# A change to a kernel

A Trainium2 kernel in raw Bass. Each change is traced through the code before it is run; then its result is given, and at the end why.

## The inputs

From the reference program:

~~~python
kernel_name = 'mk_seq_preln_d4_jaxref_r8_04e8bd'
~~~

The reference program's inputs, by name, type and shape:

~~~text
L0_attn_x: float32 [16, 256, 128]
L0_attn_Wq: float32 [128, 1024]
L0_attn_Wk: float32 [128, 1024]
L0_attn_Wv: float32 [128, 1024]
L0_attn_Wo: float32 [1024, 128]
L0_attn_W_feat: float32 [64, 128]
L0_ffn_W1: float32 [512, 128]
L0_ffn_W2: float32 [128, 512]
L0_ffn_ln_g: float32 [128]
L0_ffn_ln_b: float32 [128]
L0_ffn_router_W: float32 [64, 128]
L0_ffn_router_b: float32 [64]
L0_ffn_raw_U: float32 [64, 128]
L0_ffn_raw_V: float32 [64, 128]
L0_ffn_gamma: float32 [1, 1, 128]
L1_attn_w_q: float32 [128, 1024]
L1_attn_w_kv: float32 [128, 2048]
L1_attn_w_out: float32 [1024, 128]
L1_attn_b_out: float32 [128]
L1_attn_scale: float32 [1, 16, 1, 1]
L1_ffn_kernel: float32 [128, 128]
L1_ffn_bias: float32 [128]
L1_ffn_a: float32 [128, 16]
L1_ffn_b: float32 [16, 128]
L2_attn_Win: float32 [128, 512]
L2_attn_bin: float32 [512]
L2_attn_Wx: float32 [256, 40]
L2_attn_bx: float32 [40]
L2_attn_Wdt: float32 [8, 256]
L2_attn_bdt: float32 [256]
L2_attn_A_log: float32 [256, 16]
L2_attn_Dp: float32 [256]
L2_attn_Wout: float32 [256, 128]
L2_attn_bout: float32 [128]
L2_ffn_Wg: float32 [128, 8]
L2_ffn_bg: float32 [8]
L2_ffn_W1: float32 [8, 128, 512]
L2_ffn_b1: float32 [8, 512]
L2_ffn_W2: float32 [8, 512, 128]
L2_ffn_b2: float32 [8, 128]
L2_ffn_gamma: float32 [128]
L2_ffn_beta: float32 [128]
L3_attn_Wq: float32 [128, 128]
L3_attn_Wk: float32 [128, 128]
L3_attn_Wv: float32 [128, 128]
L3_attn_Wo: float32 [128, 128]
L3_attn_delta: float32 [128]
L3_attn_G1: float32 [128, 64]
L3_attn_G2: float32 [64, 128]
L3_attn_norm_w: float32 [128]
L3_ffn_Wqkv: float32 [6, 128, 3072]
L3_ffn_q_scale: float32 [6, 64]
L3_ffn_k_scale: float32 [6, 64]
L3_ffn_Wo: float32 [6, 1024, 128]
L3_ffn_ln_g: float32 [6, 128]
L3_ffn_ln_b: float32 [6, 128]
L3_ffn_W1: float32 [6, 128, 682]
L3_ffn_b1: float32 [6, 682]
L3_ffn_W2: float32 [6, 341, 128]
L3_ffn_b2: float32 [6, 128]
~~~

## The kernel

This version passes the check below. Parts that the changes do not touch are left out, as marked.

~~~python
from contextlib import ExitStack
import numpy as np
import concourse.bass as bass
from concourse import mybir
ALU = mybir.AluOpType
ACT = mybir.ActivationFunctionType
AX_X = mybir.AxisListType.X
F32 = mybir.dt.float32
U32 = mybir.dt.uint32
BF16 = mybir.dt.bfloat16
P = 128
BATCH, SEQ, D = 16, 256, 128
TILES = BATCH * SEQ // P
GT = 4
GN = GT * P
GROUPS = TILES // GT
GB = GN // SEQ
ST = SEQ // P
H, HD = 16, 64
PAIRS = H // 2
# ... lines 21 to 23 left out
DEPTH, WINDOW = 6, 32
MLP = D * 4 * 2 // 3
MLP_CHUNKS = [(lo, min(P, MLP - lo)) for lo in range(0, MLP, P)]
EXP_LN = "natural_log_exp_and_others"
KEYS0, CAUSAL = SEQ, SEQ + P
def signals(nc, ctx, names):
    return [ctx.enter_context(nc.semaphore(n)) for n in names.split()]
def restart(nc, sems):
    numbers = sorted(s.num for s in sems)
    starts = [n for n in numbers if n - 1 not in numbers]
    ends = [n + 1 for n in numbers if n + 1 not in numbers]
    for a, b in zip(starts, ends):
# ... lines 36 to 41 stand in the diff
        self.ident, self.bank = consts["ident"], bank
        self.stats, self.moments = sb("ln_stats_t", [P, GT, 6]), sb("ln_moments_t", [P, GT, 2])
        self.var, self.log, self.rstd = sb("ln_var_t", [P, GT]), sb("ln_log_t", [P, GT]), sb("ln_rstd_t", [P, GT])
        self.xn, self.xnT = room or (sb("ln_xn", [P, GT, D]), sb("ln_xnT", [P, GN]))
        self.sems = signals(nc, ctx, "ln_stats ln_moments ln_var ln_log ln_rstd ln_normed ln_turned ln_ready".replace("ln_", name + "_"))
# ... lines 47 to 52 stand in the diff
        for t in range(GT):
# ... lines 54 to 71 stand in the diff
            pe.transpose(self.bank[:, t * P:(t + 1) * P], self.xn[:, t, :], self.ident).then_inc(self.turned, 1)
def favor_attention(nc, x, banks, consts, w):
    EPS = 1e-6 * NF
    with ExitStack() as ctx:
        sb = lambda n, s: ctx.enter_context(nc.sbuf_tensor("favor_" + n, s, F32))
        ln = LayerNorm(nc, ctx, consts, banks[:, 7, :], "favor_ln")
        qs, ks = sb("qs", [P, 2, GN]), sb("ks", [P, 2, GN])
        qf, kf = sb("qf", [P, 2, GN]), sb("kf", [P, 2, GN])
        scores = sb("scores", [P, 2, GB, CAUSAL])
        v1 = sb("v1", [P, GT, H, HD + 1])
        den, rden = sb("den", [P, 2, GT]), sb("rden", [P, 2, GT])
        y, yT = sb("y", [P, 2, GT, D]), sb("yT", [P, PAIRS, GN])
        sems = signals(nc, ctx, "projected squared copied featured exped scored masked summed den_ready "
                                "rden_ready head_done v_projected v_copied y_turned y_copied out_ready added")
        (projected, squared, copied, featured, exped, scored, masked, summed, den_ready, rden_ready, head_done,
         v_projected, v_copied, y_turned, y_copied, out_ready, added) = sems
        sems = ln.sems + sems
        with nc.Block() as block:
            @block.sync
            def _(sp):
                sp.wait_ge(w["loaded"], w["total"])
# ... lines 93 to 98 left out
        with nc.Fori(0, GROUPS) as g:
            xg = x[:, bass.ds(g * GT, GT), :]
            with nc.Block() as block:
                @block.tensor
                def _(pe):
                    ln.tensor(pe)
                    pe.wait_ge(ln.ready, 1)
# ... lines 106 to 126 left out
                    def score(h):
# ... lines 128 to 130 left out
                        for b in range(GB):
# ... lines 132 to 136 left out
                            pe.matmul(banks[:, 4 + b, SEQ:CAUSAL], kf[:, h % 2, c + P:c + SEQ],
                                      qf[:, h % 2, c + P:c + SEQ], start=True, stop=True).then_inc(scored, 1)
# ... lines 139 to 205 left out
                def _(dve):
                    ln.vector(dve, xg)
                    def copy(h):
                        for n, s in enumerate((qs, ks)):
                            dve.wait_ge(projected, 2 * h + n + 1)
                            if h >= 2:
                                dve.wait_ge(featured, 2 * (h - 2) + n + 1)
                            dve.tensor_copy(s[0:HD, h % 2, :], banks[0:HD, n, :]).then_inc(copied, 1)
# ... lines 214 to 218 left out
                            dve.tensor_tensor(scores[:, h % 2, b, :], banks[:, 4 + b, 0:CAUSAL], consts["causal"],
                                              ALU.mult).then_inc(masked, 1)
                    def normalize(h):
                        dve.wait_ge(summed, h + 1)
                        out = banks[:, 6, 0:GT * (HD + 1)].rearrange("p (t e) -> p t e", e=HD + 1)
                        dve.tensor_scalar(den[:, h % 2, :], out[:, :, HD], EPS, None, ALU.add).then_inc(den_ready, 1)
                        dve.wait_ge(den_ready, h + 1)
                        dve.reciprocal(rden[:, h % 2, :], den[:, h % 2, :]).then_inc(rden_ready, 1)
                        dve.wait_ge(rden_ready, h + 1)
                        if h >= 4:
                            dve.wait_ge(y_turned, h // 2 - 1)
                        dve.tensor_tensor(y[:, h // 2 % 2, :, h % 2 * HD:(h % 2 + 1) * HD], out[:, :, 0:HD],
                                          spread(rden[:, h % 2, :], HD), ALU.mult)\
                            .then_inc(head_done, 1)
# ... lines 233 to 243 left out
def router_ffn(nc, x, banks, consts, w):
    DFF, NB, TOP, TAU, EPS = 512, 64, 8, 10.0, 1e-6
    CH = DFF // P
    with ExitStack() as ctx:
        sb = lambda n, s: ctx.enter_context(nc.sbuf_tensor("router_" + n, s, F32))
        ln = LayerNorm(nc, ctx, consts, banks[:, 2, :], "router_ln")
        ln2 = LayerNorm(nc, ctx, consts, banks[:, 3, :], "router_ln2")
        unT, vg = sb("unT", [P, NB]), sb("vg", [NB, D])
        rows, sq, ss, root = sb("unit_rows", [NB, 2, D]), sb("unit_sq", [NB, 2, D]), sb("unit_ss", [NB, 2]), sb("unit_root", [NB, 2])
# ... lines 253 to 256 left out
        steps, turned, read = signals(nc, ctx, "unit_steps unit_turned unit_read")
        sems = signals(nc, ctx, "widened gelu_done logits clipped exped alpha_ready top_ready left_ready phi_ready "
                                "total_ready tanh_ready eps_added coef_part coef_ready latent picked_part picked_ready "
                                "picked_turned picked_copied out_ready added")
# ... lines 261 to 263 left out
        sems = ln.sems + ln2.sems + [steps, turned, read] + sems
# ... lines 265 to 296 left out
        with nc.Fori(0, GROUPS) as g:
            xg = x[:, bass.ds(g * GT, GT), :]
# ... lines 299 to 387 left out
def cosine_attention(nc, x, banks, consts, w):
    HALF = INNER // 2
    UP = 2.0 ** 32
    with ExitStack() as ctx:
        sb = lambda n, s: ctx.enter_context(nc.sbuf_tensor("cosine_" + n, s, F32))
        ln = LayerNorm(nc, ctx, consts, banks[:, 7, :], "cosine_ln")
# ... lines 394 to 402 left out
        yT = lambda j: raw[:, 0, :, j * P:(j + 1) * P]
        sems = signals(nc, ctx, "projected squared copied reduced clamped logged rooted scaled unit_v unit_g qk_turned "
                                "qk_copied scored exped summed rden_ready head_done v_copied y_turned y_copied "
                                "out_ready added peak_ready npeak_ready")
# ... lines 407 to 409 left out
        sems = ln.sems + sems
# ... lines 411 to 427 left out
        with nc.Fori(0, GROUPS) as g:
            xg = x[:, bass.ds(g * GT, GT), :]
            with nc.Block() as block:
                @block.tensor
                def _(pe):
# ... lines 433 to 457 left out
                    def score(h):
# ... lines 459 to 463 left out
                        lo = HD * (h % 2)
# ... lines 465 to 508 left out
                def _(act):
# ... lines 510 to 532 left out
                    def exp(h):
                        for b in range(GB):
# ... lines 535 to 537 left out
                            act.activation(probs[:, h % 2, b, :], banks[:, 2 * (h % 2) + b, :], ACT.Exp,
                                           bias=npeak[:, h:h + 1], scale=peak[:, h:h + 1]).then_inc(exped, 1)
# ... lines 540 to 552 left out
                def _(dve):
# ... lines 554 to 590 left out
                    dve.tensor_tensor(xg, xg, banks[:, 4, :].rearrange("p (t d) -> p t d", d=D), ALU.add)\
                        .then_inc(added, 1)
            restart(nc, sems)
def int4_linear(nc, x, banks, consts, w):
    RANK, QMAX = 16, 7.0
    ROUND = 1.5 * 2.0 ** 23
    with ExitStack() as ctx:
        sb = lambda n, s: ctx.enter_context(nc.sbuf_tensor("int4_" + n, s, F32))
        ln = LayerNorm(nc, ctx, consts, banks[:, 2, :], "int4_ln")
        rowmax, allmax, step, rstep = sb("rowmax", [P, 1]), sb("allmax", [P, 1]), sb("step", [P, 1]), sb("rstep", [P, 1])
        wq, low = sb("wq", [P, D]), sb("low", [RANK, GN])
        quant, quant_max = signals(nc, ctx, "quant_steps quant_max")
        sems = signals(nc, ctx, "low_ready low_copied out_ready added")
        low_ready, low_copied, out_ready, added = sems
        sems = ln.sems + [quant, quant_max] + sems
        with nc.Block() as block:
            @block.sync
            def _(sp):
                sp.wait_ge(w["loaded"], w["total"])
        with nc.Block() as block:
            @block.vector
            def _(dve):
                dve.tensor_reduce(rowmax[:], w["kernel"][:], AX_X, ALU.max, apply_absolute_value=True).then_inc(quant, 1)
                dve.wait_ge(quant_max, 1)
                dve.tensor_scalar(step[:], allmax[:], 1.0 / QMAX, None, ALU.mult).then_inc(quant, 1)
                dve.wait_ge(quant, 2)
                dve.reciprocal(rstep[:], step[:]).then_inc(quant, 1)
# ... lines 618 to 626 left out
                dve.tensor_scalar(wq[:], wq[:], step[:], None, ALU.mult).then_inc(quant, 1)
            @block.gpsimd
            def _(pool):
                pool.wait_ge(quant, 1)
                pool.partition_all_reduce(allmax[:], rowmax[:], P, bass.bass_isa.ReduceOp.max).then_inc(quant_max, 1)
# ... lines 632 to 635 left out
        with nc.Fori(0, GROUPS) as g:
            xg = x[:, bass.ds(g * GT, GT), :]
            with nc.Block() as block:
                @block.tensor
                def _(pe):
                    ln.tensor(pe)
                    pe.wait_ge(ln.ready, 1)
                    pe.matmul(banks[0:RANK, 0, :], w["a"][:], ln.xnT[:], start=True, stop=True).then_inc(low_ready, 1)
# ... lines 644 to 649 left out
                    last.then_inc(out_ready, 1)
                @block.scalar
                def _(act):
                    ln.scalar(act)
                    act.wait_ge(low_ready, 1)
                    act.copy(low[:], banks[0:RANK, 0, :]).then_inc(low_copied, 1)
                @block.vector
                def _(dve):
                    ln.vector(dve, xg)
                    dve.wait_ge(out_ready, 1)
                    dve.tensor_tensor(xg, xg, banks[:, 1, :].rearrange("p (t d) -> p t d", d=D), ALU.add)\
                        .then_inc(added, 1)
            restart(nc, sems)
def state_space(nc, x, banks, consts, w):
    INNER_D, NS, RANK = 256, 16, 8
# ... lines 665 to 694 stand in the diff
                act.preload_act_table_set(EXP_LN)
                act.activation(a_neg[:], w["A_log"][:], ACT.Exp).then_inc(prep, 1)
            @block.vector
# ... lines 698 to 848 stand in the diff
    with ExitStack() as ctx:
        sb = lambda n, s, d=F32: ctx.enter_context(nc.sbuf_tensor("experts_" + n, s, d))
        ln = LayerNorm(nc, ctx, consts, banks[:, 7, :], "experts_ln")
        ln2 = LayerNorm(nc, ctx, consts, banks[:, 7, :], "experts_ln2")
        hT = sb("hT", [P, 2, CH, GN])
        peak, z, mass, rmass, prob = sb("peak", [P, GT]), sb("z", [P, GT, E]), sb("mass", [P, GT]), sb("rmass", [P, GT]), sb("prob", [P, GT, E])
        top, place, placef = sb("top", [P, GT, 8]), sb("place", [P, GT, 8], U32), sb("placef", [P, GT, 8])
        pair, rpair, share = sb("pair", [P, GT]), sb("rpair", [P, GT]), sb("share", [P, GT, TOP])
        part, weight, weightT = sb("part", [P, TOP, GT, E]), sb("weight", [P, GT, E]), sb("weightT", [E, GN])
        acc = sb("acc", [P, GT, D])
        sems = signals(nc, ctx, "logits peak_ready centred exped mass_ready rmass_ready prob_ready top_ready placed "
                                "place_copied pair_sum pair_eps rpair_ready share_ready parted weighted w_turned "
                                "w_copied bias_ready acc_ready widened gelu_done narrowed taken scaled_out shifted added")
        (logits, peak_ready, centred, exped, mass_ready, rmass_ready, prob_ready, top_ready, placed, place_copied,
         pair_sum, pair_eps, rpair_ready, share_ready, parted, weighted, w_turned, w_copied, bias_ready, acc_ready,
         widened, gelu_done, narrowed, taken, scaled_out, shifted, added) = sems
        sems = ln.sems + ln2.sems + sems
        with nc.Block() as block:
            @block.sync
            def _(sp):
                sp.wait_ge(w["loaded"], w["total"])
        with nc.Fori(0, GROUPS) as g:
            xg = x[:, bass.ds(g * GT, GT), :]
            with nc.Block() as block:
                @block.tensor
                def _(pe):
                    ln.tensor(pe)
                    pe.wait_ge(ln.ready, 1)
# ... lines 877 to 881 left out
                    def widen(e):
                        for c in range(CH):
# ... lines 884 to 886 left out
                            pe.matmul(banks[:, n % 2, :], w["W1"][:, e, c * P:(c + 1) * P], ln.xnT[:], start=True,
                                      stop=True).then_inc(widened, 1)
# ... lines 889 to 914 left out
                def _(act):
# ... lines 916 to 918 left out
                    act.activation(z[:], z[:], ACT.Exp).then_inc(exped, 1)
                    for n in range(E * CH):
                        e, c = n // CH, n % CH
                        act.wait_ge(widened, n + 1)
# ... lines 923 to 929 left out
                def _(dve):
                    ln.vector(dve, xg)
                    dve.wait_ge(logits, 1)
                    lo = banks[:, 2, 0:GT * E].rearrange("p (t e) -> p t e", e=E)
# ... lines 934 to 961 left out
                            dve.tensor_scalar(part[:, r, t, :], consts["count"], placef[:, t, r:r + 1],
                                              share[:, t, r:r + 1], ALU.is_equal, ALU.mult).then_inc(parted, 1)
# ... lines 964 to 989 left out
def gated_recurrence(nc, x, banks, consts, w):
    HEADS, HW, CHUNK, EPS = 2, 64, 64, 1e-5
    NC = GN // CHUNK
    SC = NC // GB
    with ExitStack() as ctx:
        sb = lambda n, s: ctx.enter_context(nc.sbuf_tensor("hgrn_" + n, s, F32))
        ln = LayerNorm(nc, ctx, consts, banks[:, 7, :], "hgrn_ln")
        ndelta = sb("ndelta", [P, 1])
        q, k, z, mag, logf, G = (sb("" + n, [P, GN]) for n in ("q", "k", "z", "mag", "logf", "G"))
# ... lines 999 to 1002 left out
        kv, S = sb("kv", [P, NC, D]), sb("S", [P, NC, D])
        o, osq, ms, lms, rms = sb("o", [CHUNK, NC, D]), sb("osq", [CHUNK, NC, D]), sb("ms", [CHUNK, NC * HEADS]), sb("lms", [CHUNK, NC * HEADS]), sb("rms", [CHUNK, NC * HEADS])
        oT = sb("oT", [P, GN])
        prep = signals(nc, ctx, "prep")[0]
        sems = signals(nc, ctx, "projected q_silu k_sigmoid z_biased low_copied v_ready v_copied gates gate_ready "
                                "mag_ready mag_exp mag_log logf_ready G_ready eG_ready enG_ready q_ready k_ready "
                                "keys_turned keys_copied att_ready att_masked kv_ready kv_scaled S_ready o_ready "
                                "o_gated o_squared ms_ready ms_eps ms_log rms_ready o_normed o_turned oT_ready "
                                "out_ready added")
# ... lines 1012 to 1015 left out
        sems = ln.sems + [prep] + sems
# ... lines 1017 to 1026 left out
                dve.tensor_scalar(ndelta[:], w["delta"][:], -1.0, None, ALU.mult)
        with nc.Fori(0, GROUPS) as g:
            xg = x[:, bass.ds(g * GT, GT), :]
            with nc.Block() as block:
# ... lines 1031 to 1112 left out
                def _(dve):
                    ln.vector(dve, xg)
                    dve.wait_ge(projected, 1)
                    dve.tensor_scalar(z[:], banks[:, 0, :], w["delta"][:], None, ALU.add).then_inc(z_biased, 1)
# ... lines 1117 to 1124 left out
                    dve.tensor_tensor_scan(G[:], consts["inside"], logf[:], 0.0, ALU.mult, ALU.add).then_inc(G_ready, 1)
# ... lines 1126 to 1138 left out
                    into = lambda c: (S[:, c + 1, :] if c % SC == 0 else kv[:, c, :])
# ... lines 1140 to 1170 left out
    last = pe.matmul(half[:, 1::ST, :], consts["carry"], y[:, 0::ST, D // 2:], start=False, stop=True)
# ... lines 1172 to 1177 left out
def local_step(nc, y, banks, consts, w, loaded, tables, tmp, sems, heads_of, make_of, mlp_of, parity,
# ... lines 1179 to 1184 left out
    CH = len(MLP_CHUNKS)
# ... lines 1186 to 1189 left out
     v_copied, o_turned, o_copied, out_ready, added, tabled, peaked) = attention
    (mlp_shifted, mlp_low_half, mlp_high_half, stats_done, moments_done, var_done, log_done, rstd_done, normed,
     ln_turned, ln_ready, gated, gate_taken, gelu_done, widened, hidden, biased, mlp_out_ready, joined) = mlp
# ... lines 1193 to 1197 left out
    ms, xn, xnT = tmp["mlp_ys"], tmp["mlp_xn"], tmp["mlp_xnT"]
    gate = hT = tmp["gate"]
# ... lines 1200 to 1205 left out
    A, B, M = make_of is not None, heads_of is not None, mlp_of is not None
# ... lines 1207 to 1224 left out
        n, rest = divmod(i - first, every)
        if rest == 0 and 0 <= n < units:
            do(n)
    with nc.Block() as block:
# ... lines 1229 to 1344 left out
        def _(act):
# ... lines 1346 to 1402 left out
            def gelu(_):
                full = sum(m == P for _, m in MLP_CHUNKS)
                rest = MLP_CHUNKS[-1][1]
# ... lines 1406 to 1430 left out
        def _(pool):
            if A and new_tables:
                pool.wait_ge(tabled, 3)
            for k in range(QK if A else 0):
# ... lines 1435 to 1438 left out
                for r in range(2):
                    lo, other = slice(32 * r, 32 * r + 32), slice(32 - 32 * r, 64 - 32 * r)
# ... lines 1441 to 1448 left out
        def _(dve):
# ... lines 1450 to 1484 left out
            def normalize(h):
                dve.wait_ge(summed, h + 1)
                out = banks[:, V_BANK, 0:GT * (HD + 1)].rearrange("p (t e) -> p t e", e=HD + 1)
                dve.reciprocal(rden[:, h % 2, :], out[:, :, HD]).then_inc(rden_ready, 1)
                dve.wait_ge(rden_ready, h + 1)
                if h >= 4:
                    dve.wait_ge(o_turned, h // 2 - 1)
                dve.tensor_tensor(o[:, h // 2 % 2, :, h % 2 * HD:(h % 2 + 1) * HD], out[:, :, 0:HD],
                                  spread(rden[:, h % 2, :], HD), ALU.mult).then_inc(head_done, 1)
# ... lines 1494 to 1558 left out
def local_layers(nc, x, banks, consts, t, out):
    f = "L3_ffn_"
    y = x
    with ExitStack() as ctx:
        sb = lambda n, s: ctx.enter_context(nc.sbuf_tensor("local_" + n, s, F32))
# ... lines 1564 to 1581 left out
        with ExitStack() as inner:
# ... lines 1583 to 1603 left out
            with nc.Fori(0, GROUPS) as g:
                xg = x[:, bass.ds(g * GT, GT), :]
# ... lines 1606 to 1615 left out
        def moves(layer):
# ... lines 1617 to 1624 left out
            rest = MLP_CHUNKS[-1][1]
# ... lines 1626 to 1644 left out
        with ExitStack() as inner:
            sems = signals(nc, inner, ATTENTION_SIGNALS), signals(nc, inner, MLP_SIGNALS)
            step = lambda *args, **more: local_step(nc, y, banks, consts, lw, loaded, tables, tmp, sems, *args, **more)
# ... lines 1648 to 1667 left out
        with nc.Block() as block:
            @block.sync
            def _(sp):
                sp.dma_start(back, residual).then_inc(returned, 16)
# ... lines 1672 to 1676 left out
class Weights:
    def __init__(self, nc, ctx, t, stage, prefix):
        self.nc, self.ctx, self.t, self.prefix, self.stage = nc, ctx, t, prefix, stage
        self.moves, self.tiles = [], {"loaded": signals(nc, ctx, stage + "_loaded")[0]}
    def add(self, name, shape, source):
        tile = self.ctx.enter_context(self.nc.sbuf_tensor(f"{self.stage}_w_{name}", shape, F32))
        self.tiles[name] = tile
# ... lines 1684 to 1686 left out
    def load(self, sp):
        for tile, source in self.moves:
            sp.dma_start(tile, source).then_inc(self.tiles["loaded"], 16)
def weights(nc, ctx, t):
    row = lambda a: a.rearrange("(o n) -> o n", o=1)
# ... lines 1692 to 1727 left out
    mamba = Weights(nc, ctx, t, "mamba", f)
    mamba.add("Win", [P, 512], t[f + "Win"])
    mamba.add("bin", [P, 4], t[f + "binT"])
    mamba.add("Wdp", [P, 2, 8], t[f + "Wx"].rearrange("(c p) n -> p c n", p=P)[:, :, 0:8])
    mamba.add("Wbc", [P, 2, 192], t[f + "Wbc"].rearrange("(c p) n -> p c n", p=P))
    mamba.add("bdp", [8, 1], column(t[f + "bx"][0:8]))
    mamba.add("bbc", [96, 2], t[f + "bbc"])
    mamba.add("Wdt", [8, 256], t[f + "Wdt"])
    mamba.add("bdt", [P, 2], t[f + "bdtT"])
    mamba.add("A_log", [P, 2, 16], t[f + "A_log"].rearrange("(c p) n -> p c n", p=P))
# ... lines 1738 to 1743 stand in the diff
    experts.add("bg", [1, 8], row(t[f + "bg"]))
    experts.add("W1", [P, 8, 512], t[f + "W1"].rearrange("e d f -> d e f"))
    experts.add("b1", [P, 32], t[f + "b1T"])
    experts.add("W2", [P, 8, 4, D], t[f + "W2"].rearrange("e (c p) d -> p e c d", p=P))
    experts.add("b2", [8, D], t[f + "b2"])
    experts.add("gamma", [P, D], t[f + "gamma"].partition_broadcast(P))
    experts.add("beta", [P, D], t[f + "beta"].partition_broadcast(P))
    f = "L3_attn_"
    hgrn = Weights(nc, ctx, t, "hgrn", f)
    for n, m in (("Wq", D), ("Wk", D), ("Wv", D), ("G1", 64), ("Wo", D)):
        hgrn.add(n, [P, m], t[f + n])
    hgrn.add("G2", [64, D], t[f + "G2"])
    hgrn.add("delta", [P, 1], column(t[f + "delta"]))
    hgrn.add("norm_w", [P, 1], column(t[f + "norm_w"]))
    return {"favor": favor, "router": router, "cosine": cosine, "int4": int4, "mamba": mamba, "experts": experts,
            "hgrn": hgrn}
RUN = {"favor": favor_attention, "router": router_ffn, "cosine": cosine_attention, "int4": int4_linear,
       "mamba": state_space, "experts": expert_ffn, "hgrn": gated_recurrence}
def build(nc, t, out, stages):
    with ExitStack() as ctx:
        sb = lambda n, s, d=F32: ctx.enter_context(nc.sbuf_tensor(n, s, d))
        banks = ctx.enter_context(nc.psum_tensor("banks", [P, 8, 512], F32))
        x = sb("x", [P, TILES, D])
        consts = {n: sb(n, list(t[n].shape))[:] for n in ("ident", "ones", "next", "carry", "band")}
# ... lines 1768 to 1774 stand in the diff
            def _(sp):
                sp.dma_start(x[:], t["L0_attn_x"].rearrange("b (t p) d -> p (b t) d", p=P)).then_inc(x_loaded, 16)
                for n in consts:
                    sp.dma_start(consts[n], t[n]).then_inc(consts_loaded, 16)
                for w in ws.values():
                    w.load(sp)
                sp.wait_ge(x_loaded, 16)
                sp.wait_ge(consts_loaded, 16 * len(consts))
        for stage in stages:
            if stage != "local":
                RUN[stage](nc, x, banks, consts, ws[stage].tiles)
        with nc.Block() as block:
            @block.sync
            def _(sp):
                for w in ws.values():
                    sp.wait_ge(w.tiles["loaded"], w.tiles["total"])
# ... lines 1791 to 1793 left out
        with nc.Block() as block:
            @block.sync
            def _(sp):
                sp.dma_start(out.rearrange("b (t p) d -> p (b t) d", p=P), x[:]).then_inc(stored, 16)
                sp.wait_ge(stored, 16)
def rotary():
# ... lines 1800 to 1804 left out
    scale = base[None, :].astype(np.float64) ** ((at - SEQ // 2) / (WINDOW // 2))[:, None]
# ... lines 1806 to 1809 left out
def shape_constants():
    i = np.arange(P)
    ahead = np.arange(P + WINDOW)[None, :] - i[:, None]
    seen = np.where((ahead >= 0) & (ahead <= WINDOW), 0.0, -1e30).astype(np.float32)
    band = np.concatenate([seen, seen[:, :P]], 1)
    tri = (i[:, None] <= i[None, :]).astype(np.float32)
    return {"ident": np.eye(P, dtype=np.float32), "causal": np.concatenate([tri, np.ones((P, P), np.float32), tri], 1),
            "ones": np.ones((P, P), np.float32),
            "pick": np.tile(np.repeat(np.eye(32, 16, dtype=np.float32), P, 1), (3, 1)),
            "count": np.tile(np.arange(8, dtype=np.float32), (P, 1)),
            "inside": np.tile((np.arange(GN) % 64 != 0).astype(np.float32), (P, 1)),
# ... lines 1821 to 1847 left out
~~~

## The check

Each version is built for the chip and then run in the instruction-level simulator with its race detector on. The run must end, and the outputs must be finite and agree with the reference within bounds. A version can fail by a data race, a semaphore race, a deadlock, NaN or inf, wrong values, a read of memory that it has not written, or a refusal by the build. The simulator fills memory that was never written with NaN and refuses most reads of bytes that still belong to an earlier tile.

## Change 1, to the kernel above

~~~diff
--- before.py
+++ after.py
@@ -36,6 +36,14 @@
         nc.all_engine_barrier(sems_to_clear=range(a, b))
 def spread(a, n):
     return a.unsqueeze(-1).broadcast_to([*a.shape, n])
+def pipeline(nc, step):
+    step(None, 0, 1)
+    with nc.Fori(0, (GROUPS - 2) // 2) as pair:
+        g = 2 * pair
+        step(g, g + 1, 0)
+        step(g + 1, g + 2, 1)
+    step(GROUPS - 2, GROUPS - 1, 0)
+    step(GROUPS - 1, None, 1)
 class LayerNorm:
     def __init__(self, nc, ctx, consts, bank, name, room=None):
         sb = lambda n, s: ctx.enter_context(nc.sbuf_tensor(n.replace("ln", name, 1), s, F32))
@@ -47,6 +55,9 @@
         (self.stats_done, self.moments_done, self.var_done, self.log_done, self.rstd_done, self.normed,
          self.turned, self.ready) = self.sems
     def vector(self, dve, x):
+        self.measure(dve, x)
+        self.normalize(dve, x)
+    def measure(self, dve, x):
         for t in range(GT):
             dve.bn_stats(self.stats[:, t, :], x[:, t, :]).then_inc(self.stats_done, 1)
         dve.wait_ge(self.stats_done, GT)
@@ -54,18 +65,23 @@
             dve.bn_aggr(self.moments[:, t, :], self.stats[:, t, :]).then_inc(self.moments_done, 1)
         dve.wait_ge(self.moments_done, GT)
         dve.tensor_scalar(self.var[:], self.moments[:, :, 1], LN_EPS, None, ALU.add).then_inc(self.var_done, 1)
+    def normalize(self, dve, x):
         dve.wait_ge(self.rstd_done, 1)
         for t in range(GT):
             dve.tensor_scalar(self.xn[:, t, :], x[:, t, :], self.moments[:, t, 0:1], self.rstd[:, t:t + 1],
                               ALU.subtract, ALU.mult).then_inc(self.normed, 1)
     def scalar(self, act, copy=True):
+        self.root(act)
+        if copy:
+            self.copy(act)
+    def root(self, act):
         act.wait_ge(self.var_done, 1)
         act.activation(self.log[:], self.var[:], ACT.Ln).then_inc(self.log_done, 1)
         act.wait_ge(self.log_done, 1)
         act.activation(self.rstd[:], self.log[:], ACT.Exp, scale=-0.5).then_inc(self.rstd_done, 1)
-        if copy:
-            act.wait_ge(self.turned, GT)
-            act.copy(self.xnT[:], self.bank).then_inc(self.ready, 1)
+    def copy(self, act):
+        act.wait_ge(self.turned, GT)
+        act.copy(self.xnT[:], self.bank).then_inc(self.ready, 1)
     def tensor(self, pe):
         for t in range(GT):
             pe.wait_ge(self.normed, t + 1)
@@ -665,30 +681,33 @@
     SPLIT = 3 * 32
     CH = INNER_D // P
     with ExitStack() as ctx:
-        sb = lambda n, s: ctx.enter_context(nc.sbuf_tensor("mamba_" + n, s, F32))
-        ln = LayerNorm(nc, ctx, consts, banks[:, 7, :], "mamba_ln")
+        sb = lambda n, s, d=F32: ctx.enter_context(nc.sbuf_tensor("mamba_" + n, s, d))
+        ln = LayerNorm(nc, ctx, consts, banks[:, 0, :], "mamba_ln")
         a_neg = sb("a_neg", [P, CH, NS])
-        xs, gate = sb("xs", [P, CH, GN]), sb("gate", [P, CH, GN])
-        dp = sb("dp", [RANK, GN])
+        xs_of, gate_of, delta_of, dx_of = (sb(n, [P, 2, CH, GN]) for n in ("xs", "gate", "delta", "dx"))
         whole = sb("b_and_c", [SPLIT, 2, GN])
-        parts = ctx.enter_context(nc.sbuf_tensor("mamba_parts", [SPLIT, 2, GN], BF16))
-        pick = ctx.enter_context(nc.sbuf_tensor("mamba_pick", [SPLIT, NS * P], BF16))
-        v, mag, delta, dx = (sb(n, [P, CH, GN]) for n in ("dt_in", "dt_mag", "delta", "dx"))
-        decay, drive, state, seen = (sb(n, [P, 2, CH, GN]) for n in ("decay", "drive", "state", "seen"))
+        parts_of = sb("parts", [SPLIT, 2, 2, GN], BF16)
+        pick = sb("pick", [SPLIT, NS * P], BF16)
+        v = sb("dt_in", [P, CH, GN])
+        dp = ln.xn[0:RANK].rearrange("p t d -> p (t d)")
+        decay, drive, state = (sb(n, [P, 2, CH, GN]) for n in ("decay", "drive", "state"))
+        seen = sb("seen", [P, 3, CH, GN])
         c_wide = sb("c_wide", [P, 2, GN])
-        yT = sb("yT", [P, CH, GN])
-        prep = signals(nc, ctx, "prep")[0]
-        sems = signals(nc, ctx, "widened xs_ready gate_ready lowered dp_biased whole_ready high_part rest middle_part low_part dt_ready dt_biased mag_ready mag_exp "
-                                "mag_log delta_ready dx_ready b_spread c_spread c_copied decayed driven scanned "
-                                "read_out gathered skip_added gated out_ready added")
-        (widened, xs_ready, gate_ready, lowered, dp_biased, whole_ready, high_part, rest, middle_part, low_part, dt_ready, dt_biased, mag_ready, mag_exp, mag_log,
-         delta_ready, dx_ready, b_spread, c_spread, c_copied, decayed, driven, scanned, read_out, gathered, skip_added,
-         gated, out_ready, added) = sems
+        rows = drive[0:SPLIT].rearrange("p a c n -> p (a c n)")
+        prep, pick_loaded = signals(nc, ctx, "prep pick_loaded")
+        sems = signals(nc, ctx, "widened xs_ready gate_ready lowered dp_biased whole_ready high_part rest middle_part "
+                                "low_part dt_ready dt_biased mag_ready mag_exp mag_log delta_ready dx_ready b_spread "
+                                "c_spread c_copied decayed driven scanned read_out gathered skip_added gated out_ready added")
+        (widened, xs_ready, gate_ready, lowered, dp_biased, whole_ready, high_part, rest, middle_part, low_part,
+         dt_ready, dt_biased, mag_ready, mag_exp, mag_log, delta_ready, dx_ready, b_spread, c_spread, c_copied, decayed,
+         driven, scanned, read_out, gathered, skip_added, gated, out_ready, added) = sems
         sems = ln.sems + [prep] + sems
         with nc.Block() as block:
             @block.sync
             def _(sp):
                 sp.wait_ge(w["loaded"], w["total"])
+                sp.dma_start(rows, w["pick"]).then_inc(pick_loaded, 16)
+                sp.wait_ge(pick_loaded, 16)
         with nc.Block() as block:
             @block.scalar
             def _(act):
@@ -698,151 +717,203 @@
             def _(dve):
                 dve.wait_ge(prep, 1)
                 dve.tensor_scalar(a_neg[:], a_neg[:], -1.0, None, ALU.mult).then_inc(prep, 1)
-                dve.tensor_copy(pick[:], consts["pick"])
+                dve.tensor_copy(pick[:], rows)
                 for r in range(2):
                     for c in range(CH):
                         for b in range(GB):
                             dve.memset(decay[:, r, c, b * SEQ:b * SEQ + 1], 0.0)
         restart(nc, sems)
-        with nc.Fori(0, GROUPS) as g:
-            xg = x[:, bass.ds(g * GT, GT), :]
+        MEASURE, NORMALIZE, TURN, TURNED, WIDEN, SILU, LOWER, BIAS, LOWER_C, BIAS_C, LAST_DT, SPLIT_ALL, SOFTPLUS, DELTA = \
+            0, 1, 2, 3, 4, 5, 6, 7, 8, 9, 10, 11, 12, 13
+        def step(scan_of, make_of, parity):
+            S, A = scan_of is not None, make_of is not None
+            xg = x[:, bass.ds(scan_of * GT, GT), :] if S else None
+            xa = x[:, bass.ds(make_of * GT, GT), :] if A else None
+            xs, gate, delta, dx = (a[:, parity] for a in (xs_of, gate_of, delta_of, dx_of))
+            xs_new, gate_new, delta_new, dx_new = (a[:, 1 - parity] for a in (xs_of, gate_of, delta_of, dx_of))
+            yT = xs
+            mag = delta_new
+            parts, parts_new = parts_of[:, parity], parts_of[:, 1 - parity]
             with nc.Block() as block:
                 @block.tensor
                 def _(pe):
-                    ln.tensor(pe)
-                    pe.wait_ge(ln.ready, 1)
-                    for c in range(2 * CH):
-                        pe.matmul(banks[:, c, :], w["Win"][:, c * P:(c + 1) * P], ln.xnT[:], start=True, stop=True)\
-                            .then_inc(widened, 1)
-                    pe.wait_ge(xs_ready, CH)
-                    for n, (name, lo, m) in enumerate((("Wdp", 0, RANK), ("Wbc", 0, SPLIT), ("Wbc", SPLIT, SPLIT))):
+                    def lower(n):
+                        name, lo, m = (("Wdp", 0, RANK), ("Wbc", 0, SPLIT), ("Wbc", SPLIT, SPLIT))[n]
                         for c in range(CH):
-                            last = pe.matmul(banks[0:m, 4 + n, :], w[name][:, c, lo:lo + m], xs[:, c, :],
+                            last = pe.matmul(banks[0:m, n % 2, :], w[name][:, c, lo:lo + m], xs_new[:, c, :],
                                              start=(c == 0), stop=(c == CH - 1))
                         last.then_inc(lowered, 1)
-                    pe.wait_ge(dp_biased, 1)
-                    for c in range(CH):
-                        pe.matmul(banks[:, c, :], w["Wdt"][:, c * P:(c + 1) * P], dp[:], start=True, stop=True)\
+                    def dt(c):
+                        pe.matmul(banks[:, 1 - c, :], w["Wdt"][:, c * P:(c + 1) * P], dp, start=True, stop=True)\
                             .then_inc(dt_ready, 1)
-                    pe.wait_ge(low_part, 1)
-                    pe.wait_ge(gate_ready, CH)
+                    def make(n):
+                        if n == TURN:
+                            ln.tensor(pe)
+                        if n == WIDEN:
+                            pe.wait_ge(ln.ready, 1)
+                            for c in range(2 * CH):
+                                if c >= 2:
+                                    pe.wait_ge(xs_ready, c - 1)
+                                pe.matmul(banks[:, c % 2, :], w["Win"][:, c * P:(c + 1) * P], ln.xnT[:], start=True, stop=True)\
+                                    .then_inc(widened, 1)
+                        if n == LOWER:
+                            pe.wait_ge(xs_ready, CH)
+                            pe.wait_ge(gate_ready, CH)
+                            lower(0)
+                            lower(1)
+                        if n == LOWER_C:
+                            pe.wait_ge(dp_biased, 1)
+                            lower(2)
+                            pe.wait_ge(whole_ready, 1)
+                            dt(0)
+                        if n == LAST_DT:
+                            pe.wait_ge(whole_ready, 2)
+                            dt(1)
                     def gather(n):
                         pe.wait_ge(read_out, n + 1)
                         for c in range(CH):
-                            last = pe.matmul(banks[:, 6 + c, :], consts["ident"], seen[:, n % 2, c, :],
+                            last = pe.matmul(banks[:, 6 + c, :], consts["ident"], seen[:, n % 3, c, :],
                                              start=(n == 0), stop=(n == NS - 1))
                         last.then_inc(gathered, 1)
                     for n in range(NS):
-                        row = pick[:, n * P:(n + 1) * P]
-                        if n >= 2:
-                            pe.wait_ge(driven, n - 1)
-                        pe.matmul(banks[:, 2 + n % 2, :], row, parts[:, 0, :], start=True, stop=True).then_inc(b_spread, 1)
-                        if n >= 2:
-                            pe.wait_ge(c_copied, n - 1)
-                        pe.matmul(banks[:, 4 + n % 2, :], row, parts[:, 1, :], start=True, stop=True).then_inc(c_spread, 1)
-                        if n:
-                            gather(n - 1)
-                    gather(NS - 1)
-                    pe.wait_ge(gated, CH)
-                    for t in range(GT):
-                        o = banks[:, 0, t * P:(t + 1) * P]
-                        for c in range(CH):
-                            pe.matmul(o, yT[:, c, t * P:(t + 1) * P], w["Wout"][:, c, :], start=(c == 0), stop=False)
-                        last = pe.matmul(o, consts["ones"][0:1, 0:P], w["bout"][:], start=False, stop=True)
-                    last.then_inc(out_ready, 1)
+                        if S:
+                            row = pick[:, n * P:(n + 1) * P]
+                            if n >= 2:
+                                pe.wait_ge(driven, n - 1)
+                            pe.matmul(banks[:, 2 + n % 2, :], row, parts[:, 0, :], start=True, stop=True).then_inc(b_spread, 1)
+                            if n >= 2:
+                                pe.wait_ge(c_copied, n - 1)
+                            pe.matmul(banks[:, 4 + n % 2, :], row, parts[:, 1, :], start=True, stop=True).then_inc(c_spread, 1)
+                            if n >= 2:
+                                gather(n - 2)
+                        if A:
+                            make(n)
+                    if S:
+                        gather(NS - 2)
+                        gather(NS - 1)
+                        if A:
+                            pe.wait_ge(dt_biased, CH)
+                        pe.wait_ge(gated, CH)
+                        for t in range(GT):
+                            o = banks[:, 0, t * P:(t + 1) * P]
+                            for c in range(CH):
+                                pe.matmul(o, yT[:, c, t * P:(t + 1) * P], w["Wout"][:, c, :], start=(c == 0), stop=False)
+                            last = pe.matmul(o, consts["ones"][0:1, 0:P], w["bout"][:], start=False, stop=True)
+                        last.then_inc(out_ready, 1)
                 @block.scalar
                 def _(act):
-                    act.preload_act_table_set(EXP_LN)
-                    ln.scalar(act)
-                    for c in range(CH):
-                        act.wait_ge(widened, c + 1)
-                        act.activation(xs[:, c, :], banks[:, c, :], ACT.Silu, bias=w["bin"][:, c:c + 1]).then_inc(xs_ready, 1)
-                    for c in range(CH):
-                        act.wait_ge(widened, CH + c + 1)
-                        act.activation(gate[:, c, :], banks[:, CH + c, :], ACT.Silu, bias=w["bin"][:, CH + c:CH + c + 1])\
-                            .then_inc(gate_ready, 1)
-                    act.preload_act_table_set(EXP_LN)
-                    act.wait_ge(dt_biased, CH)
-                    act.activation(mag[:], v[:], ACT.Abs).then_inc(mag_ready, 1)
-                    act.wait_ge(mag_ready, 1)
-                    act.activation(mag[:], mag[:], ACT.Exp, scale=-1.0).then_inc(mag_exp, 1)
-                    act.wait_ge(mag_exp, 1)
-                    act.activation(mag[:], mag[:], ACT.Ln, bias=1.0).then_inc(mag_log, 1)
-                    act.wait_ge(delta_ready, 1)
+                    def make(n):
+                        if n == MEASURE:
+                            ln.root(act)
+                        if n == TURNED:
+                            ln.copy(act)
+                        if n == SILU:
+                            for c in range(2 * CH):
+                                into, ready = (xs_new, xs_ready) if c < CH else (gate_new, gate_ready)
+                                act.wait_ge(widened, c + 1)
+                                act.activation(into[:, c % CH, :], banks[:, c % 2, :], ACT.Silu, bias=w["bin"][:, c:c + 1])\
+                                    .then_inc(ready, 1)
+                            act.preload_act_table_set(EXP_LN)
+                        if n == SOFTPLUS:
+                            act.wait_ge(dt_biased, CH)
+                            act.activation(mag[:], v[:], ACT.Abs).then_inc(mag_ready, 1)
+                            act.wait_ge(mag_ready, 1)
+                            act.activation(mag[:], mag[:], ACT.Exp, scale=-1.0).then_inc(mag_exp, 1)
+                            act.wait_ge(mag_exp, 1)
+                            act.activation(mag[:], mag[:], ACT.Ln, bias=1.0).then_inc(mag_log, 1)
                     for n in range(NS):
-                        if n >= 2:
-                            act.wait_ge(scanned, CH * (n - 1))
-                        for c in range(CH):
-                            into = decay[:, n % 2, c, :].rearrange("p (b s) -> p b s", s=SEQ)[:, :, 1:]
-                            act.activation(into, delta[:, c, :].rearrange("p (b s) -> p b s", s=SEQ)[:, :, 1:], ACT.Exp,
-                                           scale=a_neg[:, c, n:n + 1]).then_inc(decayed, 1)
-                        act.wait_ge(c_spread, n + 1)
-                        if n >= 2:
-                            act.wait_ge(read_out, n - 1)
-                        act.copy(c_wide[:, n % 2, :], banks[:, 4 + n % 2, :]).then_inc(c_copied, 1)
+                        if S:
+                            if n >= 2:
+                                act.wait_ge(scanned, CH * (n - 1))
+                            for c in range(CH):
+                                into = decay[:, n % 2, c, :].rearrange("p (b s) -> p b s", s=SEQ)[:, :, 1:]
+                                act.activation(into, delta[:, c, :].rearrange("p (b s) -> p b s", s=SEQ)[:, :, 1:], ACT.Exp,
+                                               scale=a_neg[:, c, n:n + 1]).then_inc(decayed, 1)
+                            act.wait_ge(c_spread, n + 1)
+                            if n >= 2:
+                                act.wait_ge(read_out, n - 1)
+                            act.copy(c_wide[:, n % 2, :], banks[:, 4 + n % 2, :]).then_inc(c_copied, 1)
+                        if A:
+                            make(n)
                 @block.gpsimd
                 def _(pool):
-                    for n in range(NS):
+                    for n in range(NS if S else 0):
                         pool.wait_ge(scanned, CH * (n + 1))
                         pool.wait_ge(c_copied, n + 1)
-                        if n >= 2:
-                            pool.wait_ge(gathered, n - 1)
-                        pool.tensor_tensor(seen[:, n % 2, :, :], state[:, n % 2, :, :],
+                        if n >= 3:
+                            pool.wait_ge(gathered, n - 2)
+                        pool.tensor_tensor(seen[:, n % 3, :, :], state[:, n % 2, :, :],
                                            c_wide[:, n % 2:n % 2 + 1, :].broadcast_to([P, CH, GN]), ALU.mult)\
                             .then_inc(read_out, 1)
                 @block.vector
                 def _(dve):
-                    ln.vector(dve, xg)
-                    dve.wait_ge(lowered, 1)
-                    dve.tensor_scalar(dp[:], banks[0:RANK, 4, :], w["bdp"][:], None, ALU.add).then_inc(dp_biased, 1)
-                    for n in range(2):
+                    def bias_whole(n):
                         dve.wait_ge(lowered, n + 2)
-                        dve.tensor_scalar(whole[:, n, :], banks[0:SPLIT, 5 + n, :], w["bbc"][:, n:n + 1], None, ALU.add)\
+                        dve.tensor_scalar(whole[:, n, :], banks[0:SPLIT, 1 - n, :], w["bbc"][:, n:n + 1], None, ALU.add)\
                             .then_inc(whole_ready, 1)
-                    for c in range(CH):
+                    def bias_dt(c):
                         dve.wait_ge(dt_ready, c + 1)
-                        dve.tensor_scalar(v[:, c, :], banks[:, c, :], w["bdt"][:, c:c + 1], None, ALU.add).then_inc(dt_biased, 1)
-                    dve.wait_ge(whole_ready, 2)
-                    dve.tensor_copy(parts[:], whole[:]).then_inc(high_part, 1)
-                    for lo, hi in ((32, 64), (64, SPLIT)):
-                        dve.wait_ge(high_part, 1)
-                        dve.tensor_tensor(whole[lo:hi], whole[lo:hi], parts[lo:hi], ALU.subtract).then_inc(rest, 1)
-                    for n, (lo, hi) in enumerate(((32, 64), (64, SPLIT))):
-                        dve.wait_ge(rest, n + 1)
-                        dve.tensor_copy(parts[lo:hi], whole[lo:hi]).then_inc(middle_part, 1)
-                    dve.wait_ge(middle_part, 2)
-                    dve.tensor_tensor(parts[64:SPLIT], whole[64:SPLIT], parts[64:SPLIT], ALU.subtract).then_inc(low_part, 1)
-                    dve.wait_ge(dt_biased, CH)
-                    dve.wait_ge(mag_log, 1)
-                    dve.scalar_tensor_tensor(delta[:], v[:], 0.0, mag[:], ALU.max, ALU.add).then_inc(delta_ready, 1)
-                    dve.wait_ge(delta_ready, 1)
-                    dve.wait_ge(xs_ready, CH)
-                    dve.tensor_tensor(dx[:], delta[:], xs[:], ALU.mult).then_inc(dx_ready, 1)
-                    dve.wait_ge(dx_ready, 1)
+                        dve.tensor_scalar(v[:, c, :], banks[:, 1 - c, :], w["bdt"][:, c:c + 1], None, ALU.add).then_inc(dt_biased, 1)
+                    def make(n):
+                        if n == MEASURE:
+                            ln.measure(dve, xa)
+                        if n == NORMALIZE:
+                            ln.normalize(dve, xa)
+                        if n == BIAS:
+                            dve.wait_ge(lowered, 1)
+                            dve.tensor_scalar(dp, banks[0:RANK, 0, :], w["bdp"][:], None, ALU.add).then_inc(dp_biased, 1)
+                            bias_whole(0)
+                        if n == BIAS_C:
+                            bias_whole(1)
+                            bias_dt(0)
+                        if n == SPLIT_ALL:
+                            bias_dt(1)
+                            dve.tensor_copy(parts_new, whole[:]).then_inc(high_part, 1)
+                            for lo, hi in ((32, 64), (64, SPLIT)):
+                                dve.wait_ge(high_part, 1)
+                                dve.tensor_tensor(whole[lo:hi], whole[lo:hi], parts_new[lo:hi], ALU.subtract).then_inc(rest, 1)
+                            for m, (lo, hi) in enumerate(((32, 64), (64, SPLIT))):
+                                dve.wait_ge(rest, m + 1)
+                                dve.tensor_copy(parts_new[lo:hi], whole[lo:hi]).then_inc(middle_part, 1)
+                            dve.wait_ge(middle_part, 2)
+                            dve.tensor_tensor(parts_new[64:SPLIT], whole[64:SPLIT], parts_new[64:SPLIT], ALU.subtract)\
+                                .then_inc(low_part, 1)
+                        if n == DELTA:
+                            dve.wait_ge(mag_log, 1)
+                            dve.scalar_tensor_tensor(delta_new, v[:], 0.0, mag[:], ALU.max, ALU.add).then_inc(delta_ready, 1)
+                            dve.wait_ge(delta_ready, 1)
+                            dve.wait_ge(xs_ready, CH)
+                            dve.tensor_tensor(dx_new, delta_new, xs_new, ALU.mult).then_inc(dx_ready, 1)
                     for n in range(NS):
-                        if n >= 2:
-                            dve.wait_ge(scanned, CH * (n - 1))
-                        dve.wait_ge(b_spread, n + 1)
-                        dve.tensor_tensor(drive[:, n % 2, :, :], dx[:],
-                                          banks[:, 2 + n % 2:3 + n % 2, :].broadcast_to([P, CH, GN]), ALU.mult)\
-                            .then_inc(driven, 1)
-                        dve.wait_ge(driven, n + 1)
-                        if n >= 2:
-                            dve.wait_ge(read_out, n - 1)
+                        if S:
+                            if n >= 2:
+                                dve.wait_ge(scanned, CH * (n - 1))
+                            dve.wait_ge(b_spread, n + 1)
+                            dve.tensor_tensor(drive[:, n % 2, :, :], dx,
+                                              banks[:, 2 + n % 2:3 + n % 2, :].broadcast_to([P, CH, GN]), ALU.mult)\
+                                .then_inc(driven, 1)
+                        if A:
+                            make(n)
+                        if S:
+                            dve.wait_ge(driven, n + 1)
+                            if n >= 2:
+                                dve.wait_ge(read_out, n - 1)
+                            for c in range(CH):
+                                dve.wait_ge(decayed, CH * n + c + 1)
+                                dve.tensor_tensor_scan(state[:, n % 2, c, :], decay[:, n % 2, c, :], drive[:, n % 2, c, :],
+                                                       0.0, ALU.mult, ALU.add).then_inc(scanned, 1)
+                    if S:
+                        dve.wait_ge(gathered, NS)
                         for c in range(CH):
-                            dve.wait_ge(decayed, CH * n + c + 1)
-                            dve.tensor_tensor_scan(state[:, n % 2, c, :], decay[:, n % 2, c, :], drive[:, n % 2, c, :],
-                                                   0.0, ALU.mult, ALU.add).then_inc(scanned, 1)
-                    dve.wait_ge(gathered, NS)
-                    for c in range(CH):
-                        dve.scalar_tensor_tensor(yT[:, c, :], xs[:, c, :], w["Dp"][:, c:c + 1], banks[:, 6 + c, :],
-                                                 ALU.mult, ALU.add).then_inc(skip_added, 1)
-                        dve.wait_ge(skip_added, c + 1)
-                        dve.tensor_tensor(yT[:, c, :], yT[:, c, :], gate[:, c, :], ALU.mult).then_inc(gated, 1)
-                    dve.wait_ge(out_ready, 1)
-                    dve.tensor_tensor(xg, xg, banks[:, 0, :].rearrange("p (t d) -> p t d", d=D), ALU.add)\
-                        .then_inc(added, 1)
+                            dve.scalar_tensor_tensor(yT[:, c, :], xs[:, c, :], w["Dp"][:, c:c + 1], banks[:, 6 + c, :],
+                                                     ALU.mult, ALU.add).then_inc(skip_added, 1)
+                            dve.wait_ge(skip_added, c + 1)
+                            dve.tensor_tensor(yT[:, c, :], yT[:, c, :], gate[:, c, :], ALU.mult).then_inc(gated, 1)
+                        dve.wait_ge(out_ready, 1)
+                        dve.tensor_tensor(xg, xg, banks[:, 0, :].rearrange("p (t d) -> p t d", d=D), ALU.add)\
+                            .then_inc(added, 1)
             restart(nc, sems)
+        pipeline(nc, step)
 def expert_ffn(nc, x, banks, consts, w):
     E, TOP, DFF, EPS = 8, 2, 512, 1e-8
     CH = DFF // P
@@ -1738,6 +1809,7 @@
     mamba.add("Dp", [P, 2], t[f + "DpT"])
     mamba.add("Wout", [P, 2, D], t[f + "Wout"].rearrange("(c p) d -> p c d", p=P))
     mamba.add("bout", [1, D], row(t[f + "bout"]))
+    mamba.tiles["pick"] = t["pick"]
     f = "L2_ffn_"
     experts = Weights(nc, ctx, t, "experts", f)
     experts.add("Wg", [P, 8], t[f + "Wg"])
@@ -1768,7 +1840,7 @@
         x_loaded, consts_loaded, stored = signals(nc, ctx, "x_loaded consts_loaded stored")
         held = ctx.enter_context(ExitStack())
         consts |= {n: held.enter_context(nc.sbuf_tensor(n, list(t[n].shape), F32))[:]
-                   for n in ("causal", "pick", "count", "inside", "blocks")}
+                   for n in ("causal", "count", "inside", "blocks")}
         ws = weights(nc, held, t)
         with nc.Block() as block:
             @block.sync
~~~

### Trace

1. Diff by hunk.
 - `pipeline`: `step(None,0,1)`, a Fori of (GROUPS-2)//2, then two closing steps.
 - LayerNorm: `vector` becomes `measure` + `normalize`; `scalar` becomes `root` + `copy`.
 - `state_space` buffers: `xs_of`, `gate_of`, `delta_of`, `dx_of` doubled by parity; `parts_of` doubled; `seen` has 3 slots; `dp` lies in `ln.xn`; `rows` lies in `drive`; the LayerNorm bank is 0; `yT` and `mag` are aliases; new `pick_loaded`.
 - Prologue: a DMA brings `pick` into `rows`, and DVE copies it to BF16.
 - `step`: scan of one group on banks 2 to 7, with production of the next group on banks 0 and 1, one `make(n)` per state index n.
 - `weights` and `build`: the `pick` constant leaves SBUF and stays a DRAM source.

2. Group coverage. TILES = 16*256/128 = 32 and GROUPS = 8, so the Fori runs 3 times with g = 0, 2, 4. The steps are (None,0,1), then (0,1,0),(1,2,1),(2,3,0),(3,4,1),(4,5,0),(5,6,1), then (6,7,0),(7,None,1). The first makes group 0 into slot 1-1 = 0, and (0,1,0) scans slot 0 and makes into slot 1. Every group is made once and scanned once from its own slot. This closes.

3. Prologue. `rows` is 96 partitions by 2*2*512 = 2048 fp32, and `pick` is [96, 16*128 = 2048]. `sp.wait_ge(pick_loaded, 16)` ends its block before DVE runs `dve.tensor_copy(pick[:], rows)`. The bytes are written before the read. `decay` column 0 of each sequence is cleared in both slots, and the activation writes only `[:, :, 1:]`.

4. Space. Per partition in this stage: the four doubled buffers add 16 KiB, `parts` 2, `seen` 4; `yT` 4, `mag` 4 and `dp` 2 go; the held `pick` returns 8. The net is +4 KiB. The weights of several stages are left out, so the total cannot be formed.

5. LayerNorm split. Are the old waits still there? `normalize` still waits `rstd_done`, `copy` still waits `turned` at GT, and `root` waits `var_done`. The order inside each engine is unchanged. Closed.

6. Banks 0 and 1 in step (None,0,1), where only `make` runs.
 - Transposes go to bank 0 and ACT copies it (`ready`). Widen c=0 uses bank 0 after `ln.ready`, c=1 bank 1, c=2 bank 0 after `xs_ready` 1, c=3 bank 1 after `xs_ready` 2.
 - `lower(0)` bank 0 and `lower(1)` bank 1 follow `xs_ready` 2 and `gate_ready` 2. `lower(2)` takes bank 0 after `dp_biased` 1; `dt(0)` takes bank 1 after `whole_ready` 1; `dt(1)` takes bank 0 after `whole_ready` 2.
 - DVE reads bank `1 - n` for `whole` (1, then 0) and bank `1 - c` for dt (1, then 0), which match.
 Each bank is reused only after its reader's increment. The Trainium skill's PSUM page says accesses by two engines must be kept apart by bank and quadrant, and these are.

7. Is `parts_new` copied from `whole` without the old `wait_ge(whole_ready, 2)`? `bias_dt(1)` waits `dt_ready` 2, and PE issues `dt(1)` only after `pe.wait_ge(whole_ready, 2)`. So both `whole` writes have completed. `scalar_tensor_tensor` on `v` is reached through `mag_log`, and ACT waited `dt_biased` at 2 before it. `dp` overwrites `ln.xn` after `lowered` 1, which lies behind `ln.ready` and so behind all four transposes. All hold.

8. Does step (None,0,1) end? With S false, the engines have only the waits of `make`. PE at WIDEN c=2 waits `xs_ready` 1; ACT reaches SILU with nothing between but TURNED, already met. `widened` 1 lets it go, then `xs_ready` rises. The later chain lowered, dp_biased, whole_ready, dt_ready, mag also moves forward. The step ends and `restart` clears the counts.

9. Step (0,1,0), S and A both true, trips n = 0 to 3.
 - n=0: PE raises `b_spread` and `c_spread` to 1. ACT writes decay 0, copies C, then `root` waits `var_done`. DVE issues drive 0, then `measure`, then scans. No cycle.
 - n=1: DVE `normalize` waits `rstd_done`, given by ACT at n=0.
 - n=2: PE does `gather(0)` after `read_out` 1, then the transposes, whose `normed` came at DVE n=1.
 - n=3: PE raises `c_spread` to 4. ACT passes `c_spread` 4, copies, then TURNED copies `xnT` and raises `ready`.

10. Trip n=4 on PE. It waits `driven` 3 and `c_copied` 3, issues spreads so that `c_spread` = 5, does `gather(2)`, then `make(4)` = WIDEN: `ln.ready` is met, c=0 and c=1 are issued (`widened` = 2). For c=2 it meets `if c >= 2: pe.wait_ge(xs_ready, c - 1)`, that is `xs_ready >= 1`. PE's program stays here, with its n=5 spreads still behind.

11. Who raises `xs_ready`? Only ACT, in `if n == SILU:` with SILU = 5. Where is that in ACT's order? `make(n)` stands at the end of the trip, after `act.wait_ge(c_spread, n + 1)`. At n=4 ACT needs `c_spread` 5, which exists, and `make(4)` does nothing on ACT. At n=5 it waits `scanned` 8 (DVE's n=3 gives it), writes two decays, then waits `c_spread >= 6`. The sixth `c_spread` is PE's matmul of trip n=5, behind the wait of step 10.

12. Could something else break that circle? `c_spread` has one producer line, `pe.matmul(banks[:, 4 + n % 2, :], ...)`, one per trip, so it stands at 5. `xs_ready` was cleared by `restart` after the previous step and is 0. PE waits for ACT's SILU, and ACT waits for PE's next C spread. Could PE pass its blocked matmul? The Trainium skill's TensorE page allows only weight loads to be pulled ahead, with matmuls in program order; ACT is strict FIFO. The cycle does not depend on timing.

13. The other engines. DVE finishes n=4 (`b_spread` 5, `decayed` 10) and stops at n=5 on `b_spread` 6. GpSimd stops at n=5 on `scanned` 12. Neither feeds `xs_ready` or `c_spread`.

14. Remaining places, briefly. `seen` with 3 slots: write n waits `gathered` n-2, so gather n-3 is done. `yT = xs` is overwritten only after the last `dx` of that slot was computed in an earlier step. `pick_loaded` is absent from `sems`, so it keeps 16; whether a later stage gets that number is not shown, and it would come after this step anyway.

15. Weighing. The certain fault is the circle PE `xs_ready >= 1` at trip 4 against ACT `c_spread >= 6` at trip 5, met in the first step that both scans and makes. Nothing before it was found to race or to read unwritten bytes. The leftover `pick_loaded` is later and only possible. The forecast is that the version hangs in step (0,1,0).

Verdict before the run: it deadlocks (chance of passing: 3 in 100).

### Result

The version deadlocked.

~~~text
DeadlockException: Deadlock detected!
simulate(): machine quiescent with 38 timeline(s) still parked — deadlock:
  core 0 I-3132: parked on SemWait { wait: SyncWait { sync_type: semaphore, id: 232, ant_name: Some("xs_ready"), wait_mode: sem_ge_imm, wait_value: Some(1), wait_reg: None }, receive_overhead_ns: 29 }
  core 0 I-3283: parked on SemWait { wait: SyncWait { sync_type: semaphore, id: 249, ant_name: Some("c_spread"), wait_mode: sem_ge_imm, wait_value: Some(6), wait_reg: None }, receive_overhead_ns: 4 }
  core 0 I-3381: parked on SemWait { wait: SyncWait { sync_type: semaphore, id: 253, ant_name: Some("scanned"), wait_mode: sem_ge_imm, wait_value: Some(12), wait_reg: None }, receive_overhead_ns: 8 }
  core 0 I-3514: parked on SemWait { wait: SyncWait { sync_type: semaphore, id: 248, ant_name: Some("b_spread"), wait_mode: sem_ge_imm, wait_value: Some(6), wait_reg: None }, receive_overhead_ns: 7 }
[cut]
~~~

## Trying a fix

Steps 10 to 12 found it: I-3132 is PE's `xs_ready` 1 in WIDEN, I-3283 ACT's `c_spread` 6 before SILU; `scanned` 12 and `b_spread` 6 follow; the message is cut. SILU needs trip 4, keeping widening whole. Step 14's uncleared `pick_loaded` is mended too.

~~~diff
--- before.py
+++ after.py
@@ -702,5 +702,5 @@
          dt_ready, dt_biased, mag_ready, mag_exp, mag_log, delta_ready, dx_ready, b_spread, c_spread, c_copied, decayed,
          driven, scanned, read_out, gathered, skip_added, gated, out_ready, added) = sems
-        sems = ln.sems + [prep] + sems
+        sems = ln.sems + [prep, pick_loaded] + sems
         with nc.Block() as block:
             @block.sync
@@ -725,5 +725,5 @@
         restart(nc, sems)
         MEASURE, NORMALIZE, TURN, TURNED, WIDEN, SILU, LOWER, BIAS, LOWER_C, BIAS_C, LAST_DT, SPLIT_ALL, SOFTPLUS, DELTA = \
-            0, 1, 2, 3, 4, 5, 6, 7, 8, 9, 10, 11, 12, 13
+            0, 1, 2, 3, 4, 4, 6, 7, 8, 9, 10, 11, 12, 13
         def step(scan_of, make_of, parity):
             S, A = scan_of is not None, make_of is not None
~~~

At trip 4 ACT needs only `c_spread` 5, issued before WIDEN, so SILU answers `xs_ready` 1 and 2 while PE waits. Later handoffs take values made in an earlier trip. `restart` clears `pick_loaded` after its wait, so no later stage can inherit 16. No tile grows. The remaining risk is a race in the overlapped steps that the deadlock hid; none was found by reading the printed lines, so a pass is likely. Chance of passing: 85 in 100.

The patched version passed the check.

The run confirms that with SILU at 4 the overlapped steps end and nothing the deadlock hid fails the check; the patched version was not run on a chip. The patch cures the fault and keeps the pipeline; the Silu work loses its own trip. "ACT needs only `c_spread` 5" is false: trip 4 also waits `scanned` 6, `read_out` 3 and `widened`, which DVE's and GpSimd's trip 2 and WIDEN itself give. "SILU needs trip 4" is too strict: by the same counts SILU at trip 3, after TURNED, would also break the circle (not run). The need of the `pick_loaded` line is not proven.

## Why change 1 failed

The rule comes from the code's counts and program order: an increment that a blocked engine waits for must not stand behind work which that same engine issues later. Before the change PE did all the widening, and ACT all the Silu work, ahead of its state loop, so no spread lay between them. The Trainium skill's TensorE page says matmuls stay in program order and ACT is strict FIFO, so a chip would hang as well (not run).

The trace in hindsight. The forecast was right. Steps 10 to 12 decided it, and step 13 predicted the other two parked waits. The result settles the circle. It also shows that the buffers fit, since the version was built and reached the simulator; step 4 could not form the total from the printed lines, and its net of +4 KiB recounts correctly (16+2+4-4-4-2-8). As to the side remark of step 14, `pick_loaded` outside `sems` and left at 16: the first run stopped before any later stage, and the patched version adds it to `sems`. Whether a later stage would have met the 16 rests on unprinted code.

To carry over. When producer work is interleaved into the trips of a consumer loop, check every wait made inside one trip: the increment it needs must sit, on the other engine, before that engine's first wait for anything that the waiting engine issues after its own wait, directly or through a third engine.
